# A change to a kernel

A Trainium2 kernel in raw Bass. Each change is traced through the code before it is run; then its result is given, and at the end why.

## The inputs

The reference program's inputs, by name, type and shape:

~~~text
x: float32 [4, 512, 512]
fside_BxS2xS2_0: float32 [4, 512, 512]
ctx_1024: float32 [4, 512, 256]
L0_attn_Wq: float32 [512, 512]
L0_attn_bq: float32 [512]
L0_attn_Wk: float32 [256, 512]
L0_attn_bk: float32 [256]
L0_attn_Wv: float32 [256, 512]
L0_attn_bv: float32 [256]
L0_attn_Wo: float32 [512, 512]
L0_attn_bo: float32 [512]
L0_attn_rand_matrix: float32 [16, 32]
L0_ffn_lut: float32 [16]
L0_ffn_gate_idx: int32 [1376, 512]
L0_ffn_up_idx: int32 [1376, 512]
L0_ffn_down_idx: int32 [512, 1376]
~~~

## The kernel

This version passes the check below. Parts that the changes do not touch are left out, as marked.

~~~python
from contextlib import ExitStack
import numpy as np
import concourse.bass as bass
from concourse import mybir
F32 = mybir.dt.float32
F16 = mybir.dt.float16
BF16 = mybir.dt.bfloat16
I32 = mybir.dt.int32
U16 = mybir.dt.uint16
ALU = mybir.AluOpType
ACT = mybir.ActivationFunctionType
AX = mybir.AxisListType
P = 128
B, S, D = 4, 512, 512
TILES = S // P
KD = D // P
H, HKV, DH = 16, 8, 32
E = DH // 2
HQK = H + HKV
NQK = HQK * DH
NQKV = NQK + HKV * DH
T8 = P // 16
# ... lines 23 to 26 left out
WIDTH = [min(P, HID - P * o) for o in range(OC)]
LUT = 16
WSCALE = 64.0
MAGIC = 1.5 * 2.0 ** 23
# ... lines 31 to 34 left out
TURN = float(np.float32(2 * np.pi * (1 - 4e-7)))
DEC = HID // 4
# ... lines 37 to 77 stand in the diff
        def pb(name, shape, dt):
            return ctx.enter_context(nc.psum_tensor(name, shape, dt))
        def sem(name):
            return ctx.enter_context(nc.semaphore(name))
# ... lines 82 to 86 left out
        gate_l = sb("gate_l", [P, KD, HID], F16)
        up_h = sb("up_h", [P, KD, HID], F16)
        up_l = sb("up_l", [P, KD, HID], F16)
        down_h = sb("down_h", [P, OC, D], F16)
# ... lines 91 to 103 stand in the diff
        phalf = sb("phalf", [P, KD], F32)
        mhalf = sb("mhalf", [P, HQK], F32)
# ... lines 106 to 136 stand in the diff
        bw = sb("bw", [P, TILES * D], F32)
        mixed = sb("mixed", [P, 2, D], F32)
        wrow = sb("wrow", [P, D], F32)
        small = sb("small", [P, 64], F32)
        peak_x, peak_w = mixed[:, 0, :], mixed[:, 1, :]
# ... lines 142 to 160 left out
        sil = ffn_reg[:, OC * D:OC * D + 2 * S].rearrange("p (b s) -> p b s", b=2)
        dec_t = ffn_reg[:, 0:16 * DEC].rearrange("p (b j n) -> p b j n", b=2, j=8)
        dec_bits = ffn_reg[:, 16 * DEC:19 * DEC].bitcast(U16).rearrange("p (b j n) -> p b j n", b=2, j=3)
        dec_i = xbuf[:, 0:2 * DEC].bitcast(I32).rearrange("p (b n) -> p b n", b=2)
# ... lines 165 to 186 stand in the diff
        x2_dram = nc.dram_tensor("x2_dram", (B, S, D), F32, kind="Internal").ap()
        const_in, wo_in, r_in, lut_in = sem("const_in"), sem("wo_in"), sem("r_in"), sem("lut_in")
        w_in, lut_ready = [sem("w_in_0"), sem("w_in_1")], sem("lut_ready")
        setup_p, setup_v, setup_a = sem("setup_p"), sem("setup_v"), sem("setup_a")
        cast_done, low_bit, bits_ready = sem("cast_done"), sem("low_bit"), sem("bits_ready")
        pool_pair = sem("pool_pair")
        idx_in = [sem("idx_in_0"), sem("idx_in_1")]
        pairs_done, picked, dec_hi, dec_lo = sem("pairs_done"), sem("picked"), sem("dec_hi"), sem("dec_lo")
        x_in = [sem(f"x_in_{m}") for m in range(TILES)]
        xnat_in, side_in, ctx_in = sem("xnat_in"), sem("side_in"), sem("ctx_in")
        x1_out, x1_back, x2_out = sem("x1_out"), sem("x1_back"), sem("x2_out")
        xres_in = [sem("xres_in_0"), sem("xres_in_1")]
# ... lines 199 to 214 stand in the diff
            sem("peak_ready"), sem("peakT_ready"), sem("ratio_ready"), sem("root_ready"),
            sem("smooth_ready"), sem("srow_ready"))
        steps_ready, quant_ready = sem("steps_ready"), sem("quant_ready")
        xqT_ready, wqT_ready, xqT_done, wqT_done = (
            sem("xqT_ready"), sem("wqT_ready"), sem("xqT_done"), sem("wqT_done"))
# ... lines 220 to 248 left out
                def slot(name, m=0):
                    beside(r, place(name, m), name)
# ... lines 251 to 262 left out
        def first(i):
            return isinstance(i, int) and i == 0
        def dec_target(k):
# ... lines 266 to 270 left out
            cols = slice(D // 2 * a, D // 2 * a + D // 2)
            return down_h[0:WIDTH[o], o, cols], down_l[0:WIDTH[o], o, cols], WIDTH[o], D // 2
        def ffn_bank(n, wide):
# ... lines 274 to 280 stand in the diff
                sp.dma_start(xa[:, m, :], xperm[0, P * m:P * m + P, :]).then_inc(x_in[m], 16)
            sp.dma_start(lut_sb[:], lut.rearrange("(a n) -> a n", a=1).broadcast_to([P, LUT])).then_inc(lut_in, 16)
# ... lines 283 to 296 left out
            for a in range(2):
                sp.dma_start(stage_w[a].rearrange("p (k n) -> p k n", k=2),
                             wqkv.rearrange("(a k p) n -> a p k n", a=2, p=P)[a]).then_inc(w_in[a], 16)
            sp.dma_start(stage_b[:, 0:NQKV], bqkv.rearrange("(a n) -> a n", a=1).broadcast_to([2, NQKV])).then_inc(const_in, 16)
            sp.dma_start(stage_b[:, NQKV:NQKV + D], bo.rearrange("(a n) -> a n", a=1).broadcast_to([2, D])).then_inc(const_in, 16)
            sp.dma_start(rowsel_sb, rowsel).then_inc(const_in, 16)
# ... lines 303 to 311 stand in the diff
                    load_idx(2)
            def decode(k, part):
                if part == 0:
# ... lines 315 to 326 stand in the diff
                        sp.wait_ge(norm_ready[1], TILES * (2 * i - 2) + m + 1)
                        sp.nop(nofuse=True)
                        sp.dma_start(xa[:, m, :], xperm[i, P * m:P * m + P, :]).then_inc(x_in[m], 16)
                slot("stats")
                sp.wait_ge(xT_ready, KD * (i + 1))
                sp.dma_start(xa[:], xnat[i].rearrange("(t p) d -> p t d", p=P)).then_inc(xnat_in, 16)
                slot("norm")
# ... lines 334 to 349 stand in the diff
                    sp.dma_start(x1_dram[i].rearrange("(t p) d -> t p d", p=P)[m], xa[:, m, :]).then_inc(x1_out, 16)
                slot("out")
# ... lines 352 to 358 stand in the diff
                elif step == "w_T" and r == 0:
                    sp.wait_ge(wqT_ready, 2 * i + 1)
                    sp.dma_start(ctx_sb, ctx_w[i].rearrange("(t p) d -> p t d", p=P)).then_inc(ctx_in, 16)
                elif step == "x_T" and r == 1:
# ... lines 363 to 387 left out
                        load_residual(j, m + 2)
            schedule(setup, attention, quant, decode, unit, sp)
# ... lines 390 to 396 stand in the diff
            pool.wait_ge(setup_p, 4)
            def cast(k):
# ... lines 399 to 405 left out
            def pair(k):
# ... lines 407 to 433 left out
            def attention(i, slot):
                def inverse_norms(m):
                    pool.wait_ge(n2_ready, TILES * i + m + 1)
                    nc.gpsimd.tensor_tensor(rn[:], rn[:], mhalf[:], ALU.pow).then_inc(rn_ready, 1)
                rsqrt_rows(0, i + 1)
                slot("stats")
                slot("norm")
# ... lines 441 to 456 stand in the diff
                if step == "norm2":
                    rsqrt_rows(1, 2 * i + 1)
# ... lines 459 to 471 left out
        def _(act):
            nc.scalar.preload_act_table(ACT.Silu)
            def setup(part):
# ... lines 475 to 478 left out
                elif part == 1:
                    act.wait_ge(setup_v, 1)
                    nc.scalar.activation(bias_h[:], stage_b, ACT.Copy).then_inc(setup_a, 1)
                    for a in range(2):
                        act.wait_ge(w_in[a], 16)
                        nc.scalar.activation(wqkv_h[:, 2 * a:2 * a + 2, :].rearrange("p k n -> p (k n)"), stage_w[a], ACT.Copy,
                                             scale=WSCALE).then_inc(setup_a, 1)
                else:
                    act.wait_ge(wo_in, 16)
                    nc.scalar.activation(wo_h[:].rearrange("p k n -> p (k n)"), stage_o, ACT.Copy,
                                         scale=WSCALE).then_inc(setup_a, 1)
            def pair(k, j):
                if k < CHUNKS:
# ... lines 492 to 497 left out
                    nc.scalar.activation(dec_t[0:rows, k % 2, j, 0:w], dec_low[k % 2][0:rows, 0:w], ACT.Identity,
                                         scale=lut_d[0:rows, j:j + 1],
                                         bias=lut_sb[0:rows, 2 * j:2 * j + 1]).then_inc(pairs_done, 1)
# ... lines 501 to 503 left out
            def normalize(a, n, src, dst):
                act.wait_ge(nmr_ready[a], n)
                for m in range(TILES):
                    nc.scalar.activation(dst[:, m, :], src[:, m, :], ACT.Identity, scale=rstd2[a][:, m:m + 1],
                                         bias=nmr2[a][:, m:m + 1]).then_inc(norm_ready[a], 1)
# ... lines 509 to 515 stand in the diff
                    nc.scalar.activation(vtok, v_psum, ACT.Copy, scale=1.0 / WSCALE).then_inc(v_ready, 1)
                normalize(0, i + 1, xa, xa)
                slot("stats")
                for k in range(KD):
                    act.wait_ge(xT_ready, KD * i + k + 1)
                    nc.scalar.activation(xnT[:, 0, k, :], fb[:, k, :], ACT.Copy).then_inc(xT_hi, 1)
                slot("norm")
                squares(0)
# ... lines 524 to 554 stand in the diff
                kd = (KD, KI)[r]
                if step == "norm2":
                    if not first(i):
# ... lines 558 to 581 left out
            def unit(j, u, wide):
                if u < OC:
# ... lines 584 to 587 left out
                    nc.scalar.activation(sil[0:M, u % 2, :], ffn_bank(2 * u, wide)[0:M], ACT.Silu,
                                         scale=1.0 / WSCALE).then_inc(silu_ready, 1)
# ... lines 590 to 595 left out
        def _(dve):
            V = nc.vector
            a_links, q_links = [0], [0]
            def setup(part):
                if part == 0:
# ... lines 601 to 604 left out
                    V.tensor_tensor(lut_d[:], pairs[:, 1], pairs[:, 0], ALU.subtract).then_inc(lut_ready, 1)
                    bits(0)
# ... lines 607 to 623 stand in the diff
                        V.scalar_tensor_tensor(out=wqkv_l[:, half, :].rearrange("p k n -> p (k n)"), in0=stage_w[a], scalar=WSCALE,
                                               in1=wqkv_h[:, half, :].rearrange("p k n -> p (k n)"),
                                               op0=ALU.mult, op1=ALU.subtract).then_inc(setup_v, 1)
# ... lines 627 to 670 left out
            def norm_stats(a, i, n, src, link):
                stats, mv = stats2[a], mv2[a]
                if src is not None:
                    for m in range(TILES):
                        if a == 0:
                            dve.wait_ge(x_in[m], 16 * (i + 1))
                        last = V.bn_stats(stats[:, m, :], src[:, m, :])
                    link(i, last)
                else:
                    stats = x1_stats
                dve.nop(nofuse=True)
                for m in range(TILES):
                    last = V.bn_aggr(mv[:, m, :], stats[:, m, :])
# ... lines 684 to 686 left out
                V.scalar_tensor_tensor(out=nmr2[a][:], in0=mv[:, :, 0], scalar=-1.0, in1=rstd2[a][:],
                                       op0=ALU.mult, op1=ALU.mult).then_inc(nmr_ready[a], 1)
            def attention(i, slot):
# ... lines 690 to 705 stand in the diff
                norm_stats(0, i, i + 1, xa, link_a)
                slot("stats")
                for k in range(KD):
# ... lines 709 to 758 stand in the diff
                    if m < TILES:
                        dve.wait_ge(attn_ready, TILES * i + m + 1)
                        V.scalar_tensor_tensor(out=xa[:, m, :], in0=fb[:, m, :], scalar=1.0 / WSCALE, in1=xa[:, m, :],
                                               op0=ALU.mult, op1=ALU.add).then_inc(x1_ready, 1)
# ... lines 763 to 767 left out
            def quant(i, step, r):
                def link(ins):
                    link_q(i, ins)
# ... lines 771 to 839 left out
            def unit(j, u, wide):
# ... lines 841 to 845 left out
                if u > OC:
# ... lines 847 to 849 left out
                    V.scalar_tensor_tensor(out=xres[:, m % 2, :], in0=ffn_bank(m, wide), scalar=1.0 / WSCALE ** 2, in1=xres[:, m % 2, :],
                                           op0=ALU.mult, op1=ALU.add).then_inc(y_done, 1)
            schedule(setup, attention, quant, decode, unit, dve)
        @block.tensor
        def _(pe):
# ... lines 855 to 865 stand in the diff
                    for a, b in ((lh, rh), (lh, rl), (ll, rh)):
                        n += 1
                        last = T.matmul(dst, a, b, start=start and n == 1, stop=stop and n == total)
                return last
            def spread(dst, cols, blocks):
                for k in range(blocks):
                    last = T.matmul(dst[:, P * k:P * k + P], cols[:, k:k + 1].broadcast_to([P, P]), id32[:],
# ... lines 873 to 877 left out
            def attention(i, slot):
                def qkv(m):
                    n = TILES * i + m + 1
                    if m == 0:
# ... lines 882 to 887 stand in the diff
                        T.matmul(fb[:, b, :], ones2[:], bias_h[:, col], start=True, stop=False)
                        last = product(fb[:, b, :], [(xnT[:, 0, k, tok], xnT[:, 1, k, tok], wqkv_h[:, k, col],
                                                      wqkv_l[:, k, col]) for k in range(KD)], start=False)
                    last.then_inc(qkv_ready, 1)
# ... lines 892 to 895 left out
                for k in range(KD):
                    for m in range(TILES):
                        last = T.transpose(fb[:, k, P * m:P * m + P], xa[:, m, P * k:P * k + P], id32[:])
                    last.then_inc(xT_ready, 1)
                slot("norm")
                qkv(0)
# ... lines 902 to 954 stand in the diff
                    row = slice(P * m, P * m + P)
                    T.matmul(fb[:, m, :], ones2[:], bias_h[:, NQKV:NQKV + D], start=True, stop=False)
                    product(fb[:, m, :], [(oT_h[:, c, row], oT_l[:, c, row], wo_h[:, c, :], wo_l[:, c, :])
                                          for c in range(4)], start=False).then_inc(attn_ready, 1)
                slot("out")
            def quant(i, step, r):
                cols, kd = (D, INT)[r], (KD, KI)[r]
                if step == "peaks_T":
# ... lines 963 to 965 left out
                    for b, peak in enumerate((peak_x, peak_w)):
                        for k in range(kd):
                            last = T.transpose(qb[:, b, P * k:P * k + P], peak[:, P * k:P * k + P], id32[:])
# ... lines 969 to 1006 left out
            def unit(j, u, wide):
                if u < OC:
# ... lines 1009 to 1015 left out
                    for w, (wh, wl) in enumerate(((gate_h, gate_l), (up_h, up_l))):
                        last = product(ffn_bank(2 * u + w, wide)[0:WIDTH[u]],
# ... lines 1018 to 1029 left out
def kernel(**inputs):
    import concourse.bacc as bacc
    from concourse.bass_utils import run_bass_kernel_spmd
# ... lines 1033 to 1045 stand in the diff
        "xnat": x,
        "side": host(inputs["fside_BxS2xS2_0"]),
        "ctx_w": host(inputs["ctx_1024"]),
        "wqkv": host(np.concatenate([np.asarray(inputs["L0_attn_Wq"]), np.asarray(inputs["L0_attn_Wk"]),
                                     np.asarray(inputs["L0_attn_Wv"])], axis=0).T),
        "bqkv": host(np.concatenate([np.asarray(inputs["L0_attn_bq"]), np.asarray(inputs["L0_attn_bk"]),
# ... lines 1052 to 1064 stand in the diff
    }
    nc = bacc.Bacc("TRN2", target_bir_lowering=False, num_devices=1)
    args = {k: nc.dram_tensor(k, a.shape, mybir.dt.from_np(a.dtype), kind="ExternalInput").ap()
            for k, a in arrays.items()}
    out = nc.dram_tensor("out", (B, S, D), F32, kind="ExternalOutput").ap()
    decoder_kernel(nc, out=out, **args)
    got = run_bass_kernel_spmd(nc, [arrays], core_ids=[0])
    return got.results[0]["out"]
~~~

## The check

Each version is built for the chip and then run in the instruction-level simulator with its race detector on. The run must end, and the outputs must be finite and agree with the reference within bounds. A version can fail by a data race, a semaphore race, a deadlock, NaN or inf, wrong values, a read of memory that it has not written, or a refusal by the build. The simulator fills memory that was never written with NaN and refuses most reads of bytes that still belong to an earlier tile.

## Change 1, to the kernel above

~~~diff
--- before.py
+++ after.py
@@ -37,41 +37,41 @@
 GU_CHUNKS = 2 * KD * HID // DEC
 CHUNKS = GU_CHUNKS + 2 * OC
 UNITS = OC + 1 + TILES
-A_LINKS = 22
+A_LINKS = 6
 Q_LINKS = 23
-PLACES = ("q_T", "q_split", "angles", "features", "features_half", "features_T", "scores", "scores_split", "mix")
+PLACES = ("rot", "n2", "proj", "angles", "scores", "mask", "mix")
 AFTER = 4 + len(PLACES) * TILES
 BEFORE = -1
 def place(name, m=0):
     return {"stats": 0, "norm": 1, "qkv": 2, "out": AFTER - 1}.get(name, 3 + len(PLACES) * m + (PLACES.index(name) if name in PLACES else 0))
 STEPS = [
-    ("norm2", 0, BEFORE), ("peak_x", 0, place("norm")), ("peak_w", 0, place("q_split", 0)),
-    ("peaks_T", 0, place("features_T", 0)), ("factors", 0, place("features_T", 0)),
+    ("norm2", 0, BEFORE), ("peak_x", 0, place("norm")), ("peak_w", 0, place("n2", 0)),
+    ("peaks_T", 0, place("angles", 0)), ("factors", 0, place("angles", 0)),
     ("spread", 0, place("scores", 0)), ("scale_x", 0, place("scores", 0)), ("scale_w", 0, place("mix", 0)),
-    ("round_x", 0, place("mix", 0)), ("ints_x", 0, place("q_split", 1)), ("round_w", 0, place("q_split", 1)),
-    ("ints_w", 0, place("angles", 1)), ("x_T", 0, place("features_half", 1)), ("w_T", 0, place("scores_split", 1)),
-    ("product_a", 0, place("mix", 1)), ("product_b", 0, place("q_split", 2)), ("peak_x", 1, place("q_split", 2)),
-    ("peak_w", 1, place("features_T", 2)), ("peaks_T", 1, place("scores_split", 2)),
-    ("factors", 1, place("scores_split", 2)), ("spread", 1, place("mix", 2)), ("scale_x", 1, place("mix", 2)),
-    ("scale_w", 1, place("q_split", 3)), ("round_x", 1, place("q_split", 3)), ("ints_x", 1, place("q_split", 3)),
-    ("round_w", 1, place("q_split", 3)), ("ints_w", 1, place("angles", 3)), ("x_T", 1, place("features", 3)),
-    ("w_T", 1, place("features_T", 3)), ("product_a", 1, place("scores", 3)), ("product_b", 1, place("mix", 3)),
+    ("round_x", 0, place("mix", 0)), ("ints_x", 0, place("n2", 1)), ("round_w", 0, place("n2", 1)),
+    ("ints_w", 0, place("proj", 1)), ("x_T", 0, place("angles", 1)), ("w_T", 0, place("mask", 1)),
+    ("product_a", 0, place("mix", 1)), ("product_b", 0, place("n2", 2)), ("peak_x", 1, place("n2", 2)),
+    ("peak_w", 1, place("angles", 2)), ("peaks_T", 1, place("mask", 2)),
+    ("factors", 1, place("mask", 2)), ("spread", 1, place("mix", 2)), ("scale_x", 1, place("mix", 2)),
+    ("scale_w", 1, place("n2", 3)), ("round_x", 1, place("n2", 3)), ("ints_x", 1, place("n2", 3)),
+    ("round_w", 1, place("n2", 3)), ("ints_w", 1, place("proj", 3)), ("x_T", 1, place("proj", 3)),
+    ("w_T", 1, place("angles", 3)), ("product_a", 1, place("scores", 3)), ("product_b", 1, place("mix", 3)),
     ("norm3", 0, place("mix", 3)), ("u_T_a", 0, place("out")), ("u_T_b", 0, AFTER)]
 UNIT_PLACE = [
-    BEFORE, place("stats"), place("qkv"), place("q_split", 0), place("features_T", 0), place("scores_split", 0),
-    place("q_split", 1), place("features_T", 1), place("scores_split", 1), place("q_split", 2),
-    place("scores_split", 2), place("mix", 2), place("angles", 3), place("scores_split", 3), place("mix", 3),
+    BEFORE, place("stats"), place("qkv"), place("n2", 0), place("angles", 0), place("mask", 0),
+    place("n2", 1), place("angles", 1), place("mask", 1), place("n2", 2),
+    place("mask", 2), place("mix", 2), place("proj", 3), place("mask", 3), place("mix", 3),
     place("out")]
 PARTS = 3
 SETUP_AT = (BEFORE, place("norm"), place("scores", 0))
 DECODE_AT = [
-    {"before": 0, "stats": 3, "norm": 3, "qkv": 3, "q_T": 1, "q_split": 2, "angles": 3, "features": 1,
-     "features_half": 1, "features_T": 1, "scores": 1, "scores_split": 3, "mix": 3, "out": 5, "after": 3},
-    {"before": 7, "stats": 3, "norm": 3, "qkv": 3, "q_T": 1, "q_split": 2, "angles": 1, "features": 1,
-     "features_half": 3, "features_T": 1, "scores": 1, "scores_split": 3, "mix": 2, "out": 6, "after": 0},
+    {"before": 0, "stats": 3, "norm": 3, "qkv": 3, "rot": 2, "n2": 3, "proj": 3, "angles": 2,
+     "scores": 1, "mask": 3, "mix": 2, "out": 5, "after": 3},
+    {"before": 7, "stats": 3, "norm": 3, "qkv": 3, "rot": 2, "n2": 2, "proj": 2, "angles": 3,
+     "scores": 1, "mask": 3, "mix": 2, "out": 6, "after": 0},
 ]
-def decoder_kernel(nc, xperm, xnat, side, ctx_w, wqkv, bqkv, wo, bo, rt, lut, gidx, uidx, didx,
-                   cosT, sinT, mask, ident, rowsel, out):
+def decoder_kernel(nc, xperm, xnat, side, ctx_w, wqkv, bqkv, wo, bo, rcos, rsin, lut, gidx, uidx, didx,
+                   cosT, sinT, mask, ident, rowsel, rsign, quarter, out):
     with ExitStack() as ctx:
         def sb(name, shape, dt):
             return ctx.enter_context(nc.sbuf_tensor(name, shape, dt))
@@ -91,13 +91,16 @@
         down_l = sb("down_l", [P, OC, D], F16)
         bias_h = sb("bias_h", [2, NQKV + D], F16)
         ones2 = sb("ones2", [2, P], F16)
-        rbd_h = sb("rbd_h", [P, 4 * E], F16)
-        rbd_l = sb("rbd_l", [P, 4 * E], F16)
+        rc_sb = sb("rc_sb", [P, P], F32)
+        rs_sb = sb("rs_sb", [P, P], F32)
+        rsign_sb = sb("rsign_sb", [P, 1], F32)
+        quarter_sb = sb("quarter_sb", [1, P], F32)
+        quarter_h = sb("quarter_h", [1, P], F16)
+        row1 = sb("row1", [1, 512], F16)
         cos_sb = sb("cos_sb", [P, TILES, DH], F32)
         sin_sb = sb("sin_sb", [P, TILES, DH], F32)
         mask_sb = sb("mask_sb", [P, 4], F32)
         id32 = sb("id32", [P, P], F32)
-        id16 = sb("id16", [P, P], F16)
         idb = sb("idb", [P, P], BF16)
         lut_sb = sb("lut_sb", [P, LUT], F32)
         lut_d = sb("lut_d", [P, LUT // 2], F32)
@@ -106,31 +109,26 @@
         xa = sb("xa", [P, TILES, D], F32)
         xnT = sb("xnT", [P, 2, KD, S], F16)
         rn = sb("rn", [P, HQK], F32)
-        region = sb("region", [P, 9216], F32)
+        region = sb("region", [P, 7936], F32)
         at = [0]
         def carve(words, dt=F32):
             a = region[:, at[0]:at[0] + words]
             at[0] += words
-            assert at[0] <= 9216, at
+            assert at[0] <= 7936, at
             return a if dt == F32 else a.bitcast(dt)
-        qc = carve(NQK).rearrange("p (h d) -> p h d", h=HQK)
-        qs = carve(NQK).rearrange("p (h d) -> p h d", h=HQK)
-        turns = carve(NQK).rearrange("p (h s e) -> p h s e", h=HQK, s=2)
-        sq = turns.rearrange("p h s e -> p h (s e)")
-        wrapped = carve(NQK).rearrange("p (h s e) -> p h s e", h=HQK, s=2)
-        feat = region[:, 0:2 * NQK].bitcast(F16).rearrange("p (h a f) -> p h a f", h=HQK, a=4)
-        feat_q, feat_k = feat[:, 0:H], feat[:, H:HQK]
-        qT_h = carve(NQK // 2, F16).rearrange("p (b t) -> p b t", b=HQK // 4)
-        qT_l = carve(NQK // 2, F16).rearrange("p (b t) -> p b t", b=HQK // 4)
-        fqT = carve(H * P // 2, F16).rearrange("p (h t) -> p h t", h=H)
-        fkT = carve(HKV * P // 2, F16)
+        def heads(a):
+            return a.rearrange("p (h d) -> p h d", h=HQK)
+        sq = carve(NQK).rearrange("p (h d) -> p h d", h=HQK)
+        qn = carve(NQK)
+        qT = carve(NQK)
+        qcos = carve(NQK)
+        qsin = carve(NQK)
+        whole = carve(NQK)
+        feat = heads(qn)
         am = carve(512)
-        am_h = carve(256, F16)
-        am_l = carve(256, F16)
         vtok = carve(256)
-        vrel = carve(256).rearrange("p (t d) -> p t d", t=T8)
-        v_h = carve(128, F16).rearrange("p (t d) -> p t d", t=T8)
-        v_l = carve(128, F16).rearrange("p (t d) -> p t d", t=T8)
+        vrel = carve(512).rearrange("p (b t d) -> p b t d", b=2, t=T8)
+        assert at[0] == 5888
         oT_h = carve(1024, F16).rearrange("p (c r) -> p c r", c=4)
         oT_l = carve(1024, F16).rearrange("p (c r) -> p c r", c=4)
         bx = sb("bx", [P, TILES * D], F32)
@@ -165,22 +163,18 @@
         dec_low = [xbuf[:, 2 * DEC:5 * DEC // 2].bitcast(U16), ffn_reg[:, 19 * DEC:20 * DEC - DEC // 2].bitcast(U16)]
         dec_cast = xbuf[:, 5 * DEC // 2:3 * DEC].bitcast(U16)
         stage_w = (bx[:], bw[:])
-        stage_o = region[:, 7168:7168 + KD * D]
+        stage_o = region[:, 5888:5888 + KD * D]
         stage_b = region[0:2, 0:NQKV + D]
         rowsel_sb = region[0:2, NQKV + D:NQKV + D + 1]
-        stage_r = wrow[:, 0:4 * E]
         fb = pb("fb", [P, 4, 512], F32)
         qb = pb("qb", [P, 2, 512], F32)
         cb = pb("cb", [P, 2, 512], F32)
         fbf = fb[:].rearrange("p b n -> p (b n)")
         qk_psum = fbf[:, 0:NQK].rearrange("p (h d) -> p h d", h=HQK)
         v_psum = fbf[:, NQK:NQKV]
-        qT_psum = fbf[:, 1024:1024 + NQK].rearrange("p (b t) -> p b t", b=HQK // 4)
-        proj_psum = fb[:, 2, 0:HQK * E].rearrange("p (h e) -> p h e", h=HQK)
-        fqT_psum = fb[:, 2, :].bitcast(F16).rearrange("p (h t) -> p h t", h=H // 2)
-        fkT_psum = fb[:, 3, :].bitcast(F16).rearrange("p (g t) -> p g t", g=HKV)
-        score_psum = fb[:, 3, :]
-        mix_psum = fb[:, 2, :].rearrange("p (t h c) -> p t h c", t=T8, h=H)
+        turn_psum = fbf[:, 1024:1024 + NQK]
+        score_psum = fb[:, 2, :]
+        mix_psum = fb[:, 3, :].rearrange("p (t h c) -> p t h c", t=T8, h=H)
         intsT_psum = qb[:].rearrange("p b n -> p (b n)").bitcast(BF16).rearrange("p (k s) -> p k s", k=4)
         vscr = nc.dram_tensor("vscr", (TILES, P, HKV * DH), F32, kind="Internal").ap()
         x1_dram = nc.dram_tensor("x1_dram", (B, S, D), F32, kind="Internal").ap()
@@ -199,16 +193,13 @@
         var_ready, rstd_ready, nmr_ready, norm_ready = (
             [sem(f"{n}_{a}") for a in "aq"] for n in ("var_ready", "rstd_ready", "nmr_ready", "norm_ready"))
         xT_ready, xT_hi, xT_lo = sem("xT_ready"), sem("xT_hi"), sem("xT_lo")
-        qkv_ready, sq_ready, v_ready, rope_parts, rot_ready, n2_ready, rn_ready = (
-            sem("qkv_ready"), sem("sq_ready"), sem("v_ready"), sem("rope_parts"), sem("rot_ready"),
-            sem("n2_ready"), sem("rn_ready"))
-        qT_ready, qT_hi, qT_lo = sem("qT_ready"), sem("qT_hi"), sem("qT_lo")
-        proj_ready, turns_ready, sine_ready, feat_hi, feat_ready = (
-            sem("proj_ready"), sem("turns_ready"), sem("sine_ready"), sem("feat_hi"), sem("feat_ready"))
-        fT_ready, fT_rest, fkT_ready, fqT_done, fkT_done = (
-            sem("fT_ready"), sem("fT_rest"), sem("fkT_ready"), sem("fqT_done"), sem("fkT_done"))
-        score_ready, masked, am_hi, am_lo = sem("score_ready"), sem("masked"), sem("am_hi"), sem("am_lo")
-        v_out, v_back, v_hi, v_lo = sem("v_out"), sem("v_back"), sem("v_hi"), sem("v_lo")
+        qkv_ready, sq_ready, v_ready, n2_ready, rn_ready = (
+            sem("qkv_ready"), sem("sq_ready"), sem("v_ready"), sem("n2_ready"), sem("rn_ready"))
+        qn_ready, qT_ready, qcos_ready, qsin_ready = sem("qn_ready"), sem("qT_ready"), sem("qcos_ready"), sem("qsin_ready")
+        turn_ready, whole_ready, part_ready, feat_ready = (
+            sem("turn_ready"), sem("whole_ready"), sem("part_ready"), sem("feat_ready"))
+        score_ready, masked = sem("score_ready"), sem("masked")
+        v_out, v_back = sem("v_out"), [sem("v_back_0"), sem("v_back_1")]
         mix_ready, o_hi, o_lo = sem("mix_ready"), sem("o_hi"), sem("o_lo")
         attn_ready, x1_ready, x1_stats_ready = sem("attn_ready"), sem("x1_ready"), sem("x1_stats_ready")
         peak_ready, peakT_ready, ratio_ready, root_ready, smooth_ready, srow_ready = (
@@ -274,7 +265,9 @@
             n = n % (4 if wide else 2)
             return cb[:, n, :] if n < 2 else fb[:, n, :]
         def o_rows(oT, m):
-            return oT.rearrange("p c (h t) -> p t h c", h=H)[:, T8 * m:T8 * m + T8]
+            return oT.rearrange("p c (h t) -> p c h t", h=H)[:, :, :, T8 * m:T8 * m + T8]
+        def mix_rows():
+            return mix_psum.rearrange("p t h c -> p c h t")
         @block.sync
         def _(sp):
             for m in range(TILES):
@@ -303,9 +296,10 @@
             sp.dma_start(cos_sb[:], cosT).then_inc(const_in, 16)
             sp.dma_start(sin_sb[:], sinT).then_inc(const_in, 16)
             sp.dma_start(mask_sb[:], mask).then_inc(const_in, 16)
-            sp.wait_ge(setup_p, 1)
-            for b in range(4):
-                sp.dma_start(stage_r[DH * b:DH * b + DH, E * b:E * b + E], rt).then_inc(r_in, 16)
+            sp.dma_start(rc_sb[:], rcos).then_inc(r_in, 16)
+            sp.dma_start(rs_sb[:], rsin).then_inc(r_in, 16)
+            sp.dma_start(rsign_sb[:], rsign).then_inc(r_in, 16)
+            sp.dma_start(quarter_sb[:], quarter).then_inc(r_in, 16)
             sp.dma_start(stage_o.rearrange("p (k n) -> p k n", k=KD), wo.rearrange("(k p) n -> p k n", p=P)).then_inc(wo_in, 16)
             def setup(part):
                 if part == 0:
@@ -315,12 +309,16 @@
                     load_idx(k + 3)
             def attention(i, slot):
                 def relayout(m):
-                    sp.wait_ge(v_ready, TILES * i + m + 1)
+                    n = TILES * i + m + 1
+                    sp.wait_ge(v_ready, n)
                     sp.dma_start(vscr[m], vtok).then_inc(v_out, 16)
-                    sp.wait_ge(v_out, 16 * (TILES * i + m + 1))
-                    if m or not first(i):
-                        sp.wait_ge(v_lo, TILES * i + m)
-                    sp.dma_start(vrel, vscr[m].rearrange("(t r) (g d) -> (r g) t d", t=T8, g=HKV)).then_inc(v_back, 16)
+                    sp.wait_ge(v_out, 16 * n)
+                    if m >= 2 or not first(i):
+                        sp.wait_ge(mix_ready, n - 2)
+                    sp.nop(nofuse=True)
+                    for q in range(4):
+                        sp.dma_start(vrel[DH * q:DH * q + DH, m % 2], vscr[m][DH * q:DH * q + DH].rearrange(
+                            "(t c) (g d) -> (c g) t d", t=T8, g=HKV)).then_inc(v_back[m % 2], 16)
                 if not first(i):
                     sp.wait_ge(x1_out, 16 * TILES * i)
                     for m in range(TILES):
@@ -334,16 +332,14 @@
                 relayout(0)
                 slot("qkv")
                 for m in range(TILES):
-                    slot("q_T", m)
-                    slot("q_split", m)
-                    slot("angles", m)
-                    slot("features", m)
-                    slot("features_half", m)
-                    slot("features_T", m)
+                    slot("rot", m)
                     if m + 1 < TILES:
                         relayout(m + 1)
+                    slot("n2", m)
+                    slot("proj", m)
+                    slot("angles", m)
                     slot("scores", m)
-                    slot("scores_split", m)
+                    slot("mask", m)
                     slot("mix", m)
                 for m in range(TILES):
                     sp.wait_ge(x1_ready, TILES * i + m + 1)
@@ -352,7 +348,7 @@
             def quant(i, step, r):
                 if step == "norm2":
                     if first(i):
-                        sp.wait_ge(setup_v, 9)
+                        sp.wait_ge(setup_v, 8)
                     else:
                         sp.wait_ge(uT_ready, KD * i)
                     sp.dma_start(bw4, side[i].rearrange("(t p) d -> p t d", p=P)).then_inc(side_in, 16)
@@ -390,7 +386,7 @@
             sp.wait_ge(out_done, 16 * TILES * B)
         @block.gpsimd
         def _(pool):
-            nc.gpsimd.memset(stage_r, 0.0).then_inc(setup_p, 1)
+            nc.gpsimd.memset(row1[:], 1.0).then_inc(setup_p, 1)
             nc.gpsimd.memset(ones2[:], 1.0).then_inc(setup_p, 1)
             nc.gpsimd.memset(phalf[:], 0.5).then_inc(setup_p, 1)
             nc.gpsimd.memset(mhalf[:], -0.5).then_inc(setup_p, 1)
@@ -441,16 +437,20 @@
                 inverse_norms(0)
                 slot("qkv")
                 for m in range(TILES):
-                    slot("q_T", m)
-                    slot("q_split", m)
-                    slot("angles", m)
-                    slot("features", m)
-                    slot("features_half", m)
-                    slot("features_T", m)
+                    n = TILES * i + m + 1
+                    pool.wait_ge(qT_ready, n)
+                    if m or not first(i):
+                        pool.wait_ge(turn_ready, n - 1)
+                    nc.gpsimd.tensor_tensor(heads(qsin), heads(qT), sin_sb[:, m, :].unsqueeze(1).broadcast_to([P, HQK, DH]),
+                                            ALU.mult).then_inc(qsin_ready, 1)
+                    slot("rot", m)
                     if m + 1 < TILES:
                         inverse_norms(m + 1)
+                    slot("n2", m)
+                    slot("proj", m)
+                    slot("angles", m)
                     slot("scores", m)
-                    slot("scores_split", m)
+                    slot("mask", m)
                     slot("mix", m)
                 slot("out")
             def quant(i, step, r):
@@ -509,7 +509,7 @@
             def attention(i, slot):
                 def squares(m):
                     n = TILES * i + m + 1
-                    act.wait_ge(rope_parts, n)
+                    act.wait_ge(qkv_ready, n)
                     nc.scalar.activation(sq, qk_psum, ACT.Square).then_inc(sq_ready, 1)
                     if m or not first(i):
                         act.wait_ge(v_out, 16 * (n - 1))
@@ -524,31 +524,20 @@
                 slot("qkv")
                 for m in range(TILES):
                     n = TILES * i + m + 1
-                    act.wait_ge(qT_ready, n)
-                    nc.scalar.activation(qT_h, qT_psum, ACT.Copy).then_inc(qT_hi, 1)
-                    slot("q_T", m)
-                    slot("q_split", m)
-                    act.wait_ge(turns_ready, n)
-                    nc.scalar.activation(turns, wrapped, ACT.Sin, scale=-TURN).then_inc(sine_ready, 1)
-                    act.wait_ge(sine_ready, n)
-                    nc.scalar.activation(feat[:, :, 0, :], turns.rearrange("p h s e -> p h (s e)"), ACT.Copy).then_inc(feat_hi, 1)
-                    slot("angles", m)
-                    act.wait_ge(v_back, 16 * n)
-                    nc.scalar.activation(v_h, vrel, ACT.Copy).then_inc(v_hi, 1)
-                    slot("features", m)
-                    act.wait_ge(fkT_ready, n)
-                    nc.scalar.activation(fkT.rearrange("p (u c g) -> p g u c", g=HKV, c=4),
-                                         fkT_psum.rearrange("p g (u c) -> p g u c", c=4), ACT.Copy).then_inc(fkT_done, 1)
-                    slot("features_half", m)
-                    slot("features_T", m)
+                    slot("rot", m)
                     if m + 1 < TILES:
                         squares(m + 1)
-                    act.wait_ge(masked, n)
-                    nc.scalar.activation(am_h, am, ACT.Copy).then_inc(am_hi, 1)
+                    slot("n2", m)
+                    act.wait_ge(turn_ready, n)
+                    nc.scalar.activation(whole, turn_psum, ACT.Copy, bias=MAGIC).then_inc(whole_ready, 1)
+                    slot("proj", m)
+                    act.wait_ge(part_ready, n)
+                    nc.scalar.activation(feat.rearrange("p h t -> p (h t)"), whole, ACT.Sin, scale=-TURN).then_inc(feat_ready, 1)
+                    slot("angles", m)
                     slot("scores", m)
-                    slot("scores_split", m)
+                    slot("mask", m)
                     act.wait_ge(mix_ready, n)
-                    nc.scalar.activation(o_rows(oT_h, m), mix_psum, ACT.Copy).then_inc(o_hi, 1)
+                    nc.scalar.activation(o_rows(oT_h, m), mix_rows(), ACT.Copy).then_inc(o_hi, 1)
                     slot("mix", m)
                 slot("out")
             def quant(i, step, r):
@@ -607,17 +596,14 @@
                 elif part == 1:
                     dve.wait_ge(const_in, 16 * 7)
                     V.tensor_scalar(stage_b, stage_b, WSCALE, None, ALU.mult).then_inc(setup_v, 1)
-                    V.tensor_copy(id16[:], id32[:]).then_inc(setup_v, 1)
                     V.tensor_copy(idb[:], id32[:]).then_inc(setup_v, 1)
                     dve.wait_ge(r_in, 64)
-                    V.tensor_scalar(stage_r, stage_r, float(1 / (2 * np.pi)), None, ALU.mult).then_inc(setup_v, 1)
-                    dve.wait_ge(setup_v, 4)
-                    V.tensor_copy(rbd_h[:], stage_r).then_inc(setup_v, 1)
+                    V.tensor_scalar(rc_sb[:], rc_sb[:], float(1 / (2 * np.pi)), None, ALU.mult).then_inc(setup_v, 1)
+                    V.tensor_scalar(rs_sb[:], rs_sb[:], rsign_sb[:], float(1 / (2 * np.pi)), ALU.mult, ALU.mult).then_inc(setup_v, 1)
+                    V.tensor_copy(quarter_h[:], quarter_sb[:]).then_inc(setup_v, 1)
                     dve.wait_ge(setup_a, 1)
                     V.scalar_tensor_tensor(out=bias_h[:], in0=bias_h[:], scalar=rowsel_sb, in1=stage_b,
                                            op0=ALU.mult, op1=ALU.add).then_inc(setup_v, 1)
-                    dve.wait_ge(setup_v, 6)
-                    V.tensor_tensor(rbd_l[:], stage_r, rbd_h[:], ALU.subtract).then_inc(setup_v, 1)
                     for a in range(2):
                         dve.wait_ge(setup_a, 2 + a)
                         half = slice(2 * a, 2 * a + 2)
@@ -690,16 +676,8 @@
                 a_links[0] = 0
                 def link(ins):
                     link_a(i, ins)
-                def rope(m):
+                def norms(m):
                     n = TILES * i + m + 1
-                    dve.wait_ge(qkv_ready, n)
-                    cosm = cos_sb[:, m, :].unsqueeze(1).broadcast_to([P, HQK, DH])
-                    sinm = sin_sb[:, m, :].unsqueeze(1).broadcast_to([P, HQK, DH])
-                    V.tensor_tensor(qc, qk_psum, cosm, ALU.mult)
-                    V.tensor_tensor(qs[:, :, 0:E], qk_psum[:, :, E:DH], sinm[:, :, 0:E], ALU.mult)
-                    V.tensor_tensor(qs[:, :, E:DH], qk_psum[:, :, 0:E], sinm[:, :, E:DH], ALU.mult).then_inc(rope_parts, 1)
-                    dve.wait_ge(rope_parts, n)
-                    V.tensor_tensor(qc, qc, qs, ALU.add).then_inc(rot_ready, 1)
                     dve.wait_ge(sq_ready, n)
                     link(V.tensor_reduce(rn[:], sq, AX.X, ALU.add))
                     V.tensor_scalar(rn[:], rn[:], (WSCALE * EPS_NORM) ** 2, None, ALU.max).then_inc(n2_ready, 1)
@@ -709,50 +687,37 @@
                     dve.wait_ge(xT_hi, KD * i + k + 1)
                     V.tensor_tensor(xnT[:, 1, k, :], fb[:, k, :], xnT[:, 0, k, :], ALU.subtract).then_inc(xT_lo, 1)
                 slot("norm")
-                rope(0)
+                norms(0)
                 slot("qkv")
                 for m in range(TILES):
                     n = TILES * i + m + 1
-                    slot("q_T", m)
-                    dve.wait_ge(qT_hi, n)
-                    V.tensor_tensor(qT_l, qT_psum, qT_h, ALU.subtract).then_inc(qT_lo, 1)
-                    slot("q_split", m)
-                    dve.wait_ge(proj_ready, n)
                     dve.wait_ge(rn_ready, n)
-                    link(V.tensor_tensor(turns[:, :, 0, :], proj_psum, rn[:].unsqueeze(2).broadcast_to([P, HQK, E]), ALU.mult))
-                    link(V.tensor_scalar(turns[:, :, 1, :], turns[:, :, 0, :], 0.25, None, ALU.add))
-                    link(V.tensor_scalar(wrapped, turns, MAGIC, None, ALU.add))
-                    flat = "p h s e -> p (h s e)"
-                    V.scalar_tensor_tensor(out=wrapped.rearrange(flat), in0=wrapped.rearrange(flat), scalar=MAGIC,
-                                           in1=turns.rearrange(flat), op0=ALU.subtract, op1=ALU.subtract).then_inc(turns_ready, 1)
+                    V.tensor_tensor(heads(qn), qk_psum, rn[:].unsqueeze(2).broadcast_to([P, HQK, DH]), ALU.mult).then_inc(qn_ready, 1)
+                    dve.wait_ge(qn_ready, n)
+                    if m or not first(i):
+                        dve.wait_ge(qsin_ready, n - 1)
+                    V.transpose(qT, qn).then_inc(qT_ready, 1)
+                    dve.wait_ge(qT_ready, n)
+                    if m or not first(i):
+                        dve.wait_ge(turn_ready, n - 1)
+                    V.tensor_tensor(heads(qcos), heads(qT), cos_sb[:, m, :].unsqueeze(1).broadcast_to([P, HQK, DH]),
+                                    ALU.mult).then_inc(qcos_ready, 1)
+                    slot("rot", m)
+                    if m + 1 < TILES:
+                        norms(m + 1)
+                    slot("n2", m)
+                    dve.wait_ge(whole_ready, n)
+                    V.scalar_tensor_tensor(out=whole, in0=whole, scalar=MAGIC, in1=turn_psum,
+                                           op0=ALU.subtract, op1=ALU.subtract).then_inc(part_ready, 1)
+                    slot("proj", m)
                     slot("angles", m)
-                    dve.wait_ge(feat_hi, n)
-                    sines = turns.rearrange("p h s e -> p h (s e)")
-                    V.tensor_tensor(feat_q[:, :, 2, :], sines[:, 0:H], feat_q[:, :, 0, :], ALU.subtract)
-                    link(V.tensor_tensor(feat_k[:, :, 1, :], sines[:, H:HQK], feat_k[:, :, 0, :], ALU.subtract))
-                    pair = feat_q.rearrange("p h (b a) f -> p h b a f", a=2)
-                    V.tensor_copy(pair[:, :, :, 1, :], pair[:, :, :, 0, :])
-                    V.tensor_copy(feat_k[:, :, 2:4, :], feat_k[:, :, 0:2, :]).then_inc(feat_ready, 1)
-                    dve.wait_ge(v_hi, n)
-                    V.tensor_tensor(v_l, vrel, v_h, ALU.subtract).then_inc(v_lo, 1)
-                    slot("features", m)
-                    dve.wait_ge(fT_ready, n)
-                    V.tensor_copy(fqT[:, 0:H // 2, :], fqT_psum).then_inc(fqT_done, 1)
-                    slot("features_half", m)
-                    dve.wait_ge(fT_rest, n)
-                    V.tensor_copy(fqT[:, H // 2:H, :], fqT_psum).then_inc(fqT_done, 1)
-                    slot("features_T", m)
-                    if m + 1 < TILES:
-                        rope(m + 1)
                     dve.wait_ge(score_ready, n)
                     V.tensor_tensor(am.rearrange("p (x c) -> p x c", c=4), score_psum.rearrange("p (x c) -> p x c", c=4),
                                     mask_sb[:].unsqueeze(1).broadcast_to([P, P, 4]), ALU.mult).then_inc(masked, 1)
                     slot("scores", m)
-                    dve.wait_ge(am_hi, n)
-                    V.tensor_tensor(am_l, am, am_h, ALU.subtract).then_inc(am_lo, 1)
-                    slot("scores_split", m)
+                    slot("mask", m)
                     dve.wait_ge(o_hi, n)
-                    V.tensor_tensor(o_rows(oT_l, m), mix_psum, o_rows(oT_h, m), ALU.subtract).then_inc(o_lo, 1)
+                    V.tensor_tensor(o_rows(oT_l, m), mix_rows(), o_rows(oT_h, m), ALU.subtract).then_inc(o_lo, 1)
                     slot("mix", m)
                 dve.wait_ge(xnat_in, 16 * (i + 1))
                 for m in range(TILES + 1):
@@ -855,11 +820,11 @@
             T = nc.tensor
             def setup(part):
                 if part == 1:
-                    pe.wait_ge(setup_v, 9)
+                    pe.wait_ge(setup_v, 8)
                     pe.wait_ge(setup_a, 3)
                     pe.wait_ge(setup_p, 4)
                 elif part == 2:
-                    pe.wait_ge(setup_v, 10)
+                    pe.wait_ge(setup_v, 9)
             def product(dst, parts, start=True, stop=True):
                 n, total = 0, 3 * len(parts)
                 for lh, ll, rh, rl in parts:
@@ -882,6 +847,7 @@
                         pe.wait_ge(xT_lo, KD * (i + 1))
                     else:
                         pe.wait_ge(v_ready, n - 1)
+                        pe.wait_ge(qn_ready, n - 1)
                     tok = slice(P * m, P * m + P)
                     for b in range(2):
                         col = slice(512 * b, 512 * b + 512)
@@ -902,53 +868,41 @@
                 slot("qkv")
                 for m in range(TILES):
                     n = TILES * i + m + 1
-                    pe.wait_ge(rot_ready, n)
+                    slot("rot", m)
+                    if m + 1 < TILES:
+                        qkv(m + 1)
+                    slot("n2", m)
+                    pe.wait_ge(qcos_ready, n)
+                    pe.wait_ge(qsin_ready, n)
                     if m:
                         pe.wait_ge(o_lo, n - 1)
-                    for b in range(HQK // 4):
-                        last = T.transpose(qT_psum[:, b, :], qc[:, 4 * b:4 * b + 4, :].rearrange("p h d -> p (h d)"), id32[:])
-                    last.then_inc(qT_ready, 1)
-                    slot("q_T", m)
-                    slot("q_split", m)
-                    pe.wait_ge(qT_lo, n)
-                    for b in range(HQK // 4):
-                        last = product(fb[:, 2, 64 * b:64 * b + 64], [(qT_h[:, b, :], qT_l[:, b, :], rbd_h[:], rbd_l[:])])
-                    last.then_inc(proj_ready, 1)
-                    if m + 1 < TILES:
-                        qkv(m + 1)
-                    slot("angles", m)
-                    slot("features", m)
+                    pe.nop(nofuse=True)
+                    for lo, hi in ((0, 512), (512, NQK)):
+                        T.matmul(turn_psum[:, lo:hi], quarter_h[:], row1[:, 0:hi - lo], start=True, stop=False)
+                        T.matmul(turn_psum[:, lo:hi], rc_sb[:], qcos[:, lo:hi], start=False, stop=False)
+                        last = T.matmul(turn_psum[:, lo:hi], rs_sb[:], qsin[:, lo:hi], start=False, stop=True)
+                    last.then_inc(turn_ready, 1)
+                    slot("proj", m)
                     pe.wait_ge(feat_ready, n)
-                    for h in range(H // 2):
-                        last = T.transpose(fqT_psum[:, h, :], feat_q[:, h].rearrange("p a f -> p (a f)"), id16[:])
-                    last.then_inc(fT_ready, 1)
-                    for g in range(HKV):
-                        last = T.transpose(fkT_psum[:, g, :], feat_k[:, g].rearrange("p a f -> p (a f)"), id16[:])
-                    last.then_inc(fkT_ready, 1)
-                    slot("features_half", m)
-                    pe.wait_ge(fqT_done, 2 * n - 1)
-                    for h in range(H // 2):
-                        last = T.transpose(fqT_psum[:, h, :], feat_q[:, H // 2 + h].rearrange("p a f -> p (a f)"), id16[:])
-                    last.then_inc(fT_rest, 1)
-                    slot("features_T", m)
-                    pe.wait_ge(fqT_done, 2 * n)
-                    pe.wait_ge(fkT_done, n)
                     for t in range(T8):
                         for q in range(4):
-                            u = 4 * t + q
-                            last = T.matmul(score_psum[DH * q:DH * q + DH, 64 * t:64 * t + 64], fkT[:, DH * u:DH * u + DH],
-                                            fqT[:, :, 4 * u:4 * u + 4], start=True, stop=True)
+                            r, four = slice(DH * q, DH * q + DH), slice(4 * t, 4 * t + 4)
+                            last = T.matmul(score_psum[r, 64 * t:64 * t + 64],
+                                            feat[r, H:HQK, four].rearrange("p g c -> p c g"),
+                                            feat[r, 0:H, four], start=True, stop=True)
                     last.then_inc(score_ready, 1)
+                    slot("angles", m)
                     slot("scores", m)
-                    slot("scores_split", m)
-                    pe.wait_ge(v_lo, n)
-                    pe.wait_ge(am_lo, n)
+                    pe.wait_ge(v_back[m % 2], 64 * (TILES // 2 * i + m // 2 + 1))
+                    pe.wait_ge(masked, n)
                     pe.nop(nofuse=True)
                     for t in range(T8):
                         for q in range(4):
-                            r, x = slice(DH * q, DH * q + DH), slice(64 * t, 64 * t + 64)
-                            last = product(fb[r, 2, x], [(v_h[r, t, :], v_l[r, t, :], am_h[r, x], am_l[r, x])])
+                            r = slice(DH * q, DH * q + DH)
+                            last = T.matmul(fb[r, 3, 64 * t:64 * t + 64], vrel[r, m % 2, t, :], am[r, 64 * t:64 * t + 64],
+                                            start=True, stop=True)
                     last.then_inc(mix_ready, 1)
+                    slot("mask", m)
                     slot("mix", m)
                 pe.wait_ge(o_lo, TILES * (i + 1))
                 for m in range(TILES):
@@ -1033,13 +987,19 @@
     def host(a):
         return np.ascontiguousarray(np.asarray(a))
     x = host(inputs["x"])
-    order = np.arange(S).reshape(S // 16, 4, 4).transpose(0, 2, 1).reshape(-1)
+    order = np.arange(S).reshape(TILES, T8, 4, 4).transpose(0, 3, 1, 2).reshape(-1)
     inv_freq = (1.0 / np.float32(10000.0) ** (np.arange(0, DH, 2, dtype=np.float32) / np.float32(DH))).astype(np.float32)
     freqs = np.arange(S, dtype=np.float32)[:, None] * inv_freq[None, :]
     emb = np.concatenate([freqs, freqs], axis=1).astype(np.float32)
-    sign = np.where(np.arange(DH) < E, -1.0, 1.0).astype(np.float32)
+    rt = np.asarray(inputs["L0_attn_rand_matrix"]).T
+    rt2 = np.concatenate([rt, rt], axis=1)
+    def blocks(a):
+        big = np.zeros((P, P), a.dtype)
+        for q in range(4):
+            big[DH * q:DH * q + DH, DH * q:DH * q + DH] = a
+        return big
     def table(a):
-        return host(a.astype(np.float32)[order].reshape(TILES, P, DH).transpose(1, 0, 2))
+        return host(a.astype(np.float32)[order].reshape(TILES, 4, DH, DH).transpose(1, 3, 0, 2).reshape(P, TILES, DH))
     token = np.arange(P) // HKV % 4
     arrays = {
         "xperm": host(x[:, order, :]),
@@ -1052,13 +1012,16 @@
                                      np.asarray(inputs["L0_attn_bv"])])),
         "wo": host(np.asarray(inputs["L0_attn_Wo"]).T),
         "bo": host(inputs["L0_attn_bo"]),
-        "rt": host(np.asarray(inputs["L0_attn_rand_matrix"]).T),
+        "rcos": host(blocks(rt2)),
+        "rsin": host(blocks(np.concatenate([rt2[E:DH], rt2[0:E]], axis=0))),
+        "rsign": host(np.where(np.arange(P) % DH < E, 1.0, -1.0).astype(np.float32).reshape(P, 1)),
+        "quarter": host((np.arange(P) % DH >= E).astype(np.float32).reshape(1, P) / 4.0),
         "lut": host(inputs["L0_ffn_lut"]),
         "gidx": host(np.asarray(inputs["L0_ffn_gate_idx"]).T),
         "uidx": host(np.asarray(inputs["L0_ffn_up_idx"]).T),
         "didx": host(np.asarray(inputs["L0_ffn_down_idx"]).T),
         "cosT": table(np.cos(emb)),
-        "sinT": table(np.sin(emb) * sign),
+        "sinT": table(np.sin(emb)),
         "mask": host((token[:, None] == np.arange(4)[None, :]).astype(np.float32) / 16.0),
         "ident": np.eye(P, dtype=np.float32),
         "rowsel": np.array([[0.0], [-1.0]], np.float32),
~~~

### Trace

1. The diff in order.
   - Constants: `A_LINKS` 22 to 6, `PLACES` 9 to 7 names, new `STEPS`, `UNIT_PLACE`, `DECODE_AT`.
   - SBUF: adds `rc_sb`, `rs_sb`, `rsign_sb`, `quarter_sb`, `quarter_h`, `row1`; drops `rbd_*`, `id16`; `region` becomes 7936 words; `stage_o` moves to 5888.
   - PSUM: `turn_psum` in banks 2 and 3, `score_psum` in 2, `mix_psum` in 3.
   - Semaphores: `qn_ready`, `qcos_ready`, `qsin_ready`, `turn_ready`, `whole_ready`, `part_ready`, two `v_back`.
   - SP: new loads, four-part `relayout`. Pool: `row1`, `qsin`. ACT: `whole`, Sin into `feat`. DVE: `norms`, `transpose`, `qcos`. PE: turn, score and mix in fp32.
   - Host: `order`, transposed tables, block matrices.

2. Link count. The old visible links per batch are 1 in `norm_stats`, 4 in `rope`, 12 for turns and 4 for `feat_k`, so 21. The constant 22 leaves one in the omitted lines of `norm_stats`. The new count is 1 + 1 + 4 from `norms` = 6, which agrees.

3. `setup_v`. The increments are stage_b 1, idb 2, rc 3, rs 4, quarter 5, bias_h 6, wqkv_l 7 and 8, wo_l 9. PE and SP wait for 8 and PE's part 2 for 9. `r_in` gets 4 x 16 = 64, as awaited. Pool still increments `setup_p` four times.

4. Region. Offsets: sq 0, qn 768, qT 1536, qcos 2304, qsin 3072, whole 3840, am 4608, vtok 5120, vrel 5376, oT_h 5888, oT_l 6912, end 7936. Does `oT_h` overwrite `stage_o` too early? ACT writes it after `mix_ready`; PE passes `setup_v` 9 in slot scores 0 before mix. `stage_b` (0 to 1536) and rowsel lie under sq, qn and qT; the first Square waits `qkv_ready`, behind PE's `setup_v` 8. Both overlaps are closed. SBUF use shrinks.

5. Places. `STEPS` is monotone: norm, n2 0, angles 0, scores 0, mix 0, n2 1, proj 1, angles 1, mask 1, through to mix 3. `DECODE_AT` per tile: 2+3+3+2+1+3+2 = 16 against 16 before; second row 2+2+2+3+1+3+2 = 15 against 15. All five engines call the seven slots in one order.

6. Can a slot close a cycle? Between rot and n2, `qkv(m+1)` needs `qn_ready` and `v_ready` from earlier. Turn, whole and part lie between n2 and proj. ACT's Sin and PE's score lie between proj and angles, DVE's mask after angles, PE's mix before slot mask, `o_hi` and `o_lo` after it. No operation before a slot needs one after it. SP issues the `v_out` DMA before it waits for `mix_ready`, so `squares(m+1)` can advance.

7. `vrel` ring, batch 0: m=0 uses half 0 and m=1 half 1 without a wait; m=2 (n=3) waits `mix_ready` 1, the reader of half 0. Batch 1, m=0 (n=5) waits 3, the last reader of half 0. PE awaits 64 at m=0, 128 at m=2, 192 at batch 1 m=0; each relayout adds 4 x 16. A later round's increments follow the mix that passed the earlier wait, so they cannot meet it. `vscr[m]` is rewritten only after a `v_ready` that follows the previous batch's mixes.

8. SBUF reuse. DVE rewrites `qn` after its own `score_ready` n-1, so PE has finished `feat`. `qT` is rewritten after `qsin_ready` n-1. `qcos` and `qsin` wait for `turn_ready` n-1. ACT's Sin into `qn` follows turn n, hence the transpose. `sq` is rewritten after `qkv_ready` n+1, behind `qn_ready` n, behind the reduction. `am` is rewritten after `o_hi`. Transpose and `qcos` each wait on the producing DVE semaphore, so the same-engine read-after-write hazard is covered. Pool sees `sin_sb` only after `qT_ready`, which follows DVE's `const_in` wait.

9. PSUM banks 2 and 3. PE's turn waits `o_lo` n-1, later than `masked` n-1. ACT reads turn, then DVE after `whole_ready`; PE writes scores after `feat_ready`, later than `part_ready`. At m=0, `xT_lo` covers both banks. Mix in bank 3 waits `masked`.

10. Banks 0 and 1. PE rewrites them after `v_ready` and `qn_ready`, so both readers have ended. Can the two readers meet in bank 1? ACT's `vtok` copy reads columns 768 to 1023; DVE's `qn` multiply reads 0 to 767 after `rn_ready`. The old `rope_parts` wait separated such reads; now `rn_ready` follows Square but no printed DVE wait names `v_ready`. The Trainium skill's PSUM page says that read against read also collides in one bank and quadrant. In time, `vtok` is 256 columns right behind Square (by the ScalarE page about 0.4 µs), while DVE first reduces 768 elements, takes a maximum and waits for Pool's power, well over 1 µs. The `v_out` wait for tile m is met by a DMA begun before a whole qkv product of 26 matmuls. The reads carry no data hazard and are apart in time, yet the order is not by semaphore. This stays a residual risk.

11. Values. DVE's 32 x 32 blocks give `qT[(q,d),(h,t)]`; the table transpose (1,3,0,2) gives (q,d),tile,t. For d below 16, q[d]sin[d] multiplies +rt[d+16]; above, -rt[d-16], matching `rsin` and `rsign`. `quarter` adds 0.25 exactly for rows 16 to 31. `whole` becomes minus the fraction, and scale -TURN gives its sine within pi.

12. Row order. Row q*32+4t+c is token 16t+4c+q, the same groups of four as before. Score M is (c,g), matching the mask; V is read as (c g), t, d. `mix_rows` and `o_rows` apply the same permutation, so `oT` keeps its layout.

13. Operands. Turn slices 0:512 and 512:768 stay in single banks; each group starts once. Score and mix use row and output quadrants both q, as the diff's removed mix product did, so different row tiles do not share a quadrant. Pool touches only SBUF; the DVE part operation has one PSUM input. The strided three-dimensional fp32 stationary operand has M=32 and its partitions in dim 0.

14. Weighing: no certain fault was found. The riskiest new access is DVE's `qn` read of bank 1 beside ACT's `vtok` read, kept apart by the chain Square, reduction, power, `rn_ready` but not by `v_ready`. The riskiest write, DMA into `vrel`, is closed by `sp.wait_ge(mix_ready, n - 2)`. The forecast is a pass, with a bank conflict as the main alternative.

Verdict before the run: it passes the check (chance of passing: 71 in 100).

### Result

The version was refused by the build.

~~~text
AssertionError: matmul: the stationary operand (lhsT) lowers to [[7936, 32], [1, 4], [32, 8]], which must be a [K, M] pattern with exactly one free dimension (got 3 dims including the partition dim); slice or rearrange lhsT so its free dims merge (the compiler back end: "RHS AP can only have one free dimension")
  line 983, in _: schedule(setup, attention, quant, decode, unit, pe)
  line 245, in schedule: one_round(0)
  line 243, in one_round: attention(r, slot)
  line 890, in attention: last = T.matmul(score_psum[r, 64 * t:64 * t + 64],
~~~

## Trying a fix

The message concerns the score matmul's `lhsT`. Its pattern is 32 partitions at the 7936-word row step of `region`, then 4 tokens at step 1 and 8 key heads at step 32. The change made `feat = heads(qn)`, which is head-major, and took `feat[r, H:HQK, four]` in order `p c g`. One step would need the token step to be 8 times the head step, but it is 1 against 32. Step 13 of the trace accepted this operand by its partitions and M=32 alone. Order (c, g) must stay, because `mask` and `vrel` use it. Key features therefore have to be stored token-major, at 8 * token + head. ACT already writes them, so splitting its Sin by queries and keys supplies that layout without a further copy. The turn and mix stationary operands already have one free dimension.

~~~diff
--- before.py
+++ after.py
@@ -125,5 +125,6 @@
         qsin = carve(NQK)
         whole = carve(NQK)
-        feat = heads(qn)
+        feat_q = heads(qn)[:, 0:H]
+        feat_k = qn[:, H * DH:NQK]
         am = carve(512)
         vtok = carve(256)
@@ -533,5 +534,7 @@
                     slot("proj", m)
                     act.wait_ge(part_ready, n)
-                    nc.scalar.activation(feat.rearrange("p h t -> p (h t)"), whole, ACT.Sin, scale=-TURN).then_inc(feat_ready, 1)
+                    nc.scalar.activation(feat_q, heads(whole)[:, 0:H], ACT.Sin, scale=-TURN).then_inc(feat_ready, 1)
+                    nc.scalar.activation(feat_k.rearrange("p (t g) -> p g t", g=HKV), heads(whole)[:, H:HQK], ACT.Sin,
+                                         scale=-TURN).then_inc(feat_ready, 1)
                     slot("angles", m)
                     slot("scores", m)
@@ -884,11 +887,11 @@
                     last.then_inc(turn_ready, 1)
                     slot("proj", m)
-                    pe.wait_ge(feat_ready, n)
+                    pe.wait_ge(feat_ready, 2 * n)
                     for t in range(T8):
                         for q in range(4):
                             r, four = slice(DH * q, DH * q + DH), slice(4 * t, 4 * t + 4)
                             last = T.matmul(score_psum[r, 64 * t:64 * t + 64],
-                                            feat[r, H:HQK, four].rearrange("p g c -> p c g"),
-                                            feat[r, 0:H, four], start=True, stop=True)
+                                            feat_k[r, 4 * HKV * t:4 * HKV * t + 4 * HKV],
+                                            feat_q[r, :, four], start=True, stop=True)
                     last.then_inc(score_ready, 1)
                     slot("angles", m)
~~~

Each key operand becomes 32 adjacent words in order (c, g), so it has one free dimension and the score rows keep their meaning. The two Sin writes cover words 0 to 511 and 512 to 767 of `qn`, and PE waits for both through `2 * n`. No space is added. The build stopped before simulation, so a numerical fault, a race or a bank conflict may still be hidden; a pass remains more likely. Chance of passing: 70 in 100.

The patched version failed with a data race.

~~~text
PsumBankConflict: PSUM bank conflict (core 0): DVE READ(fb) and the earlier Activation READ(fb) both use PSUM bank 1, partitions 0-31, and nothing orders them: the earlier instruction is Activation instruction #34 and engine DVE is only synchronized with Activation instructions through #33. Two engines may not access one 2048-byte PSUM bank within the same 32-partition quadrant at the same time, reads included and whether or not their bytes overlap (here partitions 0-127 on Activation and 0-127 on DVE): the bank is one single-ported RAM per partition and the hardware does not arbitrate. On trn2 the NEFF runs to completion and NRT reports TRAINIUM_NC_ERROR_TYPE_PSUM_COLLISION (NRT_EXEC_COMPLETED_WITH_ERR, code 1004), a colliding read can return corrupted data and a colliding Activation or DVE write is mostly dropped; measured for every pairing of a PE write, an Activation read or write and a DVE read or write in one block, clean across quadrants and across banks. Order the two with a semaphore wait, or put them on different banks. (neuron-cc's scheduler fences such pairs, in a pass co
~~~

### A second try, on top of the first

The first fault is gone: the build accepts the score operands, and a conflict that the refusal hid now shows. Bank 1 holds columns 512 to 1023 of `fbf`. ACT's `vtok` copy reads 768 to 1023, and DVE's `qn` multiply reads 0 to 767, so both use bank 1 on all partitions. DVE knows ACT through #33, most likely the Square behind `sq_ready`; #34 is then the `vtok` copy. `rn_ready` comes from that Square through the reduction and Pool, so it says nothing of the copy. Step 10 of the trace named this gap but relied on timing. The change set it off by moving the DVE read behind Square. DVE must wait for `v_ready` n before the multiply. PE already waits for both readers, and later reads of banks 2 and 3 are ordered by `whole_ready` and `o_hi`.

~~~diff
--- before.py
+++ after.py
@@ -696,4 +696,5 @@
                     n = TILES * i + m + 1
                     dve.wait_ge(rn_ready, n)
+                    dve.wait_ge(v_ready, n)
                     V.tensor_tensor(heads(qn), qk_psum, rn[:].unsqueeze(2).broadcast_to([P, HQK, DH]), ALU.mult).then_inc(qn_ready, 1)
                     dve.wait_ge(qn_ready, n)
~~~

`v_ready` n rises when the copy completes, so the two bank 1 reads no longer overlap. The copy needs only `qkv_ready` n and the `v_out` of tile n-1, both issued before this DVE point in slot order, so no cycle closes. No space or link count changes. The simulation stopped at an early DVE instruction, so later races, the fp32 score and mix tiles and the values remain untested. Chance of passing: 66 in 100.

The patched version passed the check.

The run confirms the two patches together; no run tested the operand patch without the wait through to the end, and the patched version was not run on a chip. The wait cures the bank 1 conflict and gives up only the overlap of DVE's multiply with ACT's `vtok` copy.

## Why change 1 failed

The rule that a stationary operand has exactly one free dimension comes from the build's message. Two free dims merge only when the outer step equals the inner step times the inner count. Before the change, ACT's copy into `fkT` packed the keys, so `fkT[:, DH * u:DH * u + DH]` was one contiguous run.

The run showed a second fault. The Trainium skill's page "PSUM — Partial Sum Buffer" says that two engines must not access one bank and quadrant at the same time. Reads against reads are included, even where their columns are disjoint. Order in time without a semaphore does not satisfy the race detector. Before the change, Square and the `vtok` copy after it waited for `rope_parts`, which follows the last DVE read of `qk_psum`.

On a chip. The build refuses this version, so no program exists and nothing reaches a chip.

The trace in hindsight. Step 13 went wrong. It described "The strided three-dimensional fp32 stationary operand has M=32 and its partitions in dim 0" and accepted it on size and partitions. It never wrote out the free steps or asked whether they merge. The removal of the copy into `fkT` marked the place to look. That exactly one free dim is demanded is the message's rule, which the trace did not have.

Step 10 rightly found bank 1 read by ACT's `vtok` copy and DVE's `qn` multiply with no wait on `v_ready` between them. It then relied on timing and called the gap a residual risk. Step 14 went wrong in the same way: it called the reads "kept apart" by Square, reduction, power and `rn_ready`, a chain that never waits for the copy. Once the build accepted the operands, the checker refused exactly that pair. The patched version adds `dve.wait_ge(v_ready, n)` and passes. A gap that a step has already named calls for a failing verdict, or for the wait, and not for an estimate of time.

To carry over. When a change feeds a matmul's stationary operand straight from a strided or rearranged view in place of a packed copy, write out its [step, count] pairs and check that the free dims merge into one: outer step equal to inner step times inner count. When two engines access one PSUM bank and quadrant, reads included, name the semaphore wait, or the chain of waits, that orders them; an estimated gap in time does not count.
